# A change to a kernel

A Trainium2 kernel in raw Bass. Each change is traced through the code before it is run; then its result is given, and at the end why.

## The inputs

From the reference program:

~~~python
kernel_name = 'mk_gnn_resnorm_d1_gnn_r8_2c6a2f'
~~~

The reference program's inputs, by name, type and shape:

~~~text
x: float32 [6250, 128]
src: int32 [106250]
dst: int32 [106250]
edge_attr_128: float32 [106250, 128]
L0_gnn_W1_ni: float32 [128, 128]
L0_gnn_W1_nj: float32 [128, 128]
L0_gnn_W1_fij: float32 [128, 128]
L0_gnn_W1_node: float32 [128, 128]
L0_gnn_attn1: float32 [128]
L0_gnn_W2_ni: float32 [128, 128]
L0_gnn_W2_nj: float32 [128, 128]
L0_gnn_W2_fij: float32 [128, 128]
L0_gnn_W2_node: float32 [128, 128]
L0_gnn_attn2: float32 [128]
~~~

## The kernel

This version passes the check below. Parts that the changes do not touch are left out, as marked.

~~~python
import concourse.bass as bass
from concourse import mybir
from contextlib import ExitStack
N, E, D = 6250, 106250, 128
P = 128
# ... lines 6 to 12 stand in the diff
NT = CH * TC
NG = CH * GC
NS = -(-(N + P) // W)
NP = NS * W
XB = 3
BIG = 1e38
SLOPE = 0.2
# ... lines 20 to 28 stand in the diff
        self.uses_before = [(n - 1) * ((CH + XB - 1 - b) // XB) for b in range(XB)]
        self.dst_in = sem(f"dst_in{n}")
        self.xt_made = sem(f"xt_made{n}")
# ... lines 32 to 38 stand in the diff
        self.h1_made = sem(f"h1_made{n}")
        self.h1_stored = [sem(f"h1_stored{n}_{g}") for g in range(GS)] if h1_out is not None else None
        self.soft_pe = sem(f"soft_pe{n}")
        self.soft_dve = sem(f"soft_dve{n}")
        self.soft_act = sem(f"soft_act{n}")
        self.a_made = sem(f"a_made{n}")
        self.num_made = sem(f"num_made{n}")
        self.num_added = sem(f"num_added{n}")
        self.dve_step = sem(f"dve_step{n}")
class Parts:
    def __init__(self, sem, name):
        self.high = sem(f"{name}_high")
        self.rest = sem(f"{name}_rest")
        self.middle = sem(f"{name}_middle")
        self.low = sem(f"{name}_low")
        self.stored = [sem(f"{name}_stored{q}") for q in range(4)]
class Steps:
    def __init__(self, eng, sem):
        self.eng, self.sem, self.base, self.k = eng, sem, 0, 0
# ... lines 58 to 61 left out
def above(eng, sem, value):
    if not isinstance(value, int) or value > 0:
        eng.wait_ge(sem, value)
def program(nc, eT, xT, xrows, idxC, dstT, dstC, dst8, ends, w_fij1, w_ni1, w_nj1, w_node1, attn1,
            w_fij2, w_ni2, w_nj2, w_node2, attn2, out):
# ... lines 67 to 74 stand in the diff
    relrow = nc.dram_tensor("relrow", [NG, W], bf16, kind="Internal").ap()
    relrow_g = nc.dram_tensor("relrow_g", [NG, W], bf16, kind="Internal").ap()
    ctx = ExitStack()
    with ctx:
        def sb(name, shape, dt=f32):
            return ctx.enter_context(nc.sbuf_tensor(name, shape, dt))
        def pb(name):
            return ctx.enter_context(nc.psum_tensor(name, [P, W], f32))
        def sem(name):
            return ctx.enter_context(nc.semaphore(name))
        ident = sb("ident", [P, P])
# ... lines 86 to 92 stand in the diff
        attn = sb("attn", [P, 2])
        attn_at = sb("attn_at", [P, 2, 2 * TC - 1])
        FIJ, NI, NJ, NODE = 0, 1, 2, 3
        dst_rows = sb("dst_rows", [TC, P], i32)
        rel_col = sb("rel_col", [P, NT])
        fits = sb("fits", [1, 4], i32)
        span = sb("span", [1, NG])
# ... lines 100 to 105 stand in the diff
        penC = sb("penC", [1, NT + 1], bf16)
        penA = sb("penA", [1, NT + 1], bf16)
        penE = sb("penE", [1, NT + 1], bf16)
        edge_in = [sb(f"edge_in{g}", [P, W]) for g in range(GS)]
        window = [sb(f"window{g}", [P, 3 * TG, P], bf16) for g in range(GS)]
        rel_bc = [sb(f"rel_bc{g}", [P, W], bf16) for g in range(GS)]
        xsrc = [sb(f"xsrc{b}", [P, TC, 2 * P]) for b in range(XB)]
        idx_slot = [sb(f"idx_slot{b}", [P, TC], i32) for b in range(XB)]
        onehot = [sb(f"onehot{s}", [P, W], bf16) for s in range(2)]
        zc = [sb(f"zc{s}", [P, W]) for s in range(2)]
# ... lines 116 to 122 stand in the diff
        pen = sb("pen", [TC, P + 1])
        isF = sb("isF", [TC, P])
# ... lines 125 to 142 left out
        wcol = sb("wcol", [P, TC + 1])
        relc = sb("relc", [P, TC])
        zs = h1[0:2]
# ... lines 146 to 165 stand in the diff
        mv = sb("mv", [P, TG, 2])
        std = sb("std", [P, TG])
# ... lines 168 to 170 left out
        bZ = [pb("bZ0"), pb("bZ1")]
        bAG = [pb("bAG0"), pb("bAG1")]
# ... lines 173 to 185 left out
        rel_stored = sem("rel_stored")
        fits_made = sem("fits_made")
        attn_made = sem("attn_made")
# ... lines 189 to 196 stand in the diff
        p_ni_copied = sem("p_ni_copied")
        p_ni_stored = four("p_ni_stored")
        x_copied = sem("x_copied")
        p_parts = Parts(sem, "p")
        m_ht = sem("m_ht")
        m_h0 = sem("m_h0")
        m_zero = sem("m_zero")
        m_proj = sem("m_proj")
        m_parts = Parts(sem, "m")
# ... lines 206 to 220 left out
        rows4 = lambda t, m: t[bass.ds(m * W, W), :].rearrange("(b p) d -> p b d", p=P)
        slot_uses = [(NS + 3 - q) // 4 for q in range(4)]
# ... lines 223 to 230 left out
                body(m, m % 2, m % 4, m // 4)
        def reached(m, first):
# ... lines 233 to 266 stand in the diff
            sp.dma_start(idx_slot[0][:, :], idxC[0, :, :]).then_inc(idx_in[0], 16)
            sp.dma_start(dst8_t[:, :, :], dst8).then_inc(rel8_in, 16)
            sp.dma_start(base_all[:, :], ends[0:1, :].partition_broadcast(P)).then_inc(graph_in, 16)
            sp.dma_start(dst_col[:, :], dstT).then_inc(graph_in, 16)
            sp.dma_start(base_row[:, :], ends[0:1, :]).then_inc(graph_in, 16)
            sp.dma_start(last_row[:, :], ends[1:2, :]).then_inc(graph_in, 16)
            sp.dma_start(idx_slot[1][:, :], idxC[1, :, :]).then_inc(idx_in[1], 16)
            def slab_in(arrived, used):
                def body(m, s, q, t):
                    above(sp, used, m - 3)
                    sp.dma_start(slab[q], xT[:, bass.ds(m * W, W)]).then_inc(arrived[q], 16)
                return body
            def ni_out(m, q):
                sp.wait_ge(p_ni_copied, m + 1)
                sp.dma_start(rows4(x_table, m)[:, :, D:2 * D], part_ni[q]).then_inc(p_ni_stored[q], 16)
            slab_p = slab_in(p_in, p_made)
# ... lines 283 to 289 left out
            sp.wait_ge(rel8_made, 1)
            sp.dma_start(relrow.rearrange("(p a) w -> p (a w)", a=2),
# ... lines 292 to 307 stand in the diff
                        if g == GS - 1 and idx_to is not None:
                            sp.dma_start(idx_slot[idx_to][:, :], idxC[bass.ds(c + 2, 1), :, :].rearrange(
                                "o p t -> (o p) t")).then_inc(idx_in[idx_to], 16)
                        if g == GC - 2:
                            if isinstance(c, int) and c == 0:
                                if L.n == 2:
                                    sp.wait_ge(L1.soft_dve, CH * 6)
                            else:
                                sp.wait_ge(L.soft_dve, (c - 1) * 6 + 1)
                            sp.dma_start(dst_rows[:, :], dstC[bass.ds(c, 1), :, :].rearrange("o t p -> (o t) p")
                                         ).then_inc(L.dst_in, 16)
                        if L.h1_out is not None:
                            above(sp, L.h1_made, n - (GS - 1))
                        sp.dma_start(edge_in[q][:, :], L.edges_in[bass.ds(n, 1), :, :].rearrange(
                            "o p w -> (o p) w")).then_inc(L.loaded[q], 16)
# ... lines 323 to 341 stand in the diff
            def store_h1(L, n, q):
                sp.wait_ge(L.h1_made, n + 1)
                sp.dma_start(L.h1_out[bass.ds(n, 1), :, :].rearrange("o p w -> (o p) w"), h1[q][:, :]
                             ).then_inc(L.h1_stored[q], 16)
            def layer(L, narrow):
                chunk = load_layer(L, narrow)
# ... lines 348 to 355 left out
                if L.n == 1:
                    sp.wait_ge(L.z_made, NG)
                    for c in range(2):
                        sp.dma_start(idx_slot[c][:, :], idxC[c, :, :]).then_inc(idx_in[c], 16)
                if L.h1_out is not None:
                    for n in range(NG - GS, NG):
                        store_h1(L, n, n % GS)
                    for q in range(GS):
                        sp.wait_ge(L.h1_stored[q], 16 * (NG // GS))
            sp.wait_ge(fits_made, 1)
            fit = nc.sync.value_load(fits[0:1, 0:1], min_val=0, max_val=1)
            def either(L):
                with sp.If(fit == 1):
                    layer(L, True)
# ... lines 370 to 377 stand in the diff
                if rows is table_rows:
                    sp.wait_ge(m_ni_copied, m + 1)
                sp.dma_start(rows4(table, m), rows[q]).then_inc(stored[q], 16)
            slab_m = slab_in(m_in, m_h0)
            def middle(m, s, q, t):
                slab_m(m, s, q, t)
                if reached(m, 2):
                    rows_out(h0_table, table_rows, m_rows_copied, m_rows_stored, m - 2, (q - 2) % 4)
            sp.wait_ge(L1.num_made, CH // XB * XB * GC)
            slabs(sp, middle)
            for m in (NS - 2, NS - 1):
# ... lines 389 to 395 stand in the diff
                slab_e(m, s, q, t)
                if reached(m, 2):
                    rows_out(out, out_rows, e_out, e_stored, m - 2, (q - 2) % 4)
            sp.wait_ge(L2.num_made, CH // XB * XB * GC)
# ... lines 400 to 403 left out
            sp.dma_start(out[m * W:N, :], out_rows[q][0:N - m * W, 0, :]).then_inc(e_stored[q], 16)
            for q in range(4):
                sp.wait_ge(e_stored[q], 16 * slot_uses[q])
        @block.gpsimd
        def _(pool):
# ... lines 409 to 417 left out
            def layer(L):
                def chunk(c, b, again, rounds):
                    x_only = L.n == 1 and isinstance(c, int) and c == 0
                    table, width = (xrows, P) if x_only else (L.table, 2 * P)
                    pool.wait_ge(idx_in[b], (rounds + (L.uses_before[b] + 1)) * 16)
                    pool.sem_inc(pool_passed, 1)
                    for g in range(GC):
                        if again:
                            pool.wait_ge(L.num_made, (c - XB) * GC + g + 1)
                            pool.sem_inc(pool_passed, 1)
                        for i in range(g * TG, g * TG + TG):
                            pool.indirect_dma_start(
                                xsrc[b][:, i, 0:width], None, table,
                                bass.IndirectOffsetOnAxis(ap=idx_slot[b][:, i:i + 1], axis=0)
# ... lines 432 to 446 stand in the diff
                    for b in range(XB):
                        chunk(j * XB + (XB + b), b, True, j + 1)
                for c in range(XB + turns * XB, CH):
                    chunk(c, c % XB, True, c // XB)
# ... lines 451 to 457 stand in the diff
            for k, w in enumerate(consts):
                act.dma_start(wts[:, k, :], w).then_inc(const_in, 16)
            act.dma_start(attn[:, 0:1], attn1).then_inc(const_in, 16)
            act.dma_start(attn[:, 1:2], attn2).then_inc(const_in, 16)
            even = N // P * P
# ... lines 463 to 469 stand in the diff
            def layer(L):
                def slot(c, g, front, soft):
                    n, s = c * GC + g, g % 2
                    if soft and g == 3:
                        act.wait_ge(L.soft_dve, (c - 1) * 6 + 3)
                        nc.scalar.activation(aexp[:, :], seg[:, :], ACT.Exp)
                        nc.scalar.activation(ecar[0:1, 1:2], ecar[0:1, 0:1], ACT.Exp).then_inc(L.soft_act, 1)
# ... lines 477 to 485 stand in the diff
                        nc.scalar.copy(score_sb[:, :], bSC[0:TC, 0:P]).then_inc(L.score_copied, 1)
                    if L.n == 1 and isinstance(c, int) and c == 0 and g < GC - 1:
                        copy_rows(n + 1, 1 - s)
                def copy_rows(n, s):
                    act.wait_ge(L.xt_made, n + 1)
                    above(act, L.z_made, n - 1)
                    nc.scalar.copy(xsT[s][:, :], bXT[:, :]).then_inc(L.xt_copied, 1)
                def turn(c, front, soft):
                    for g in range(GC):
# ... lines 495 to 500 left out
                    turn(c, True, True)
                turn(CH - 1, True, True)
# ... lines 503 to 509 stand in the diff
                    above(act, m_rows_stored[u], w * 16)
                    nc.scalar.copy(table_rows[u][:, :, 0:P], (bXT, bX2)[s][:, :].rearrange("p (b d) -> p b d", d=P)
                                   ).then_inc(m_rows_copied, 1)
            slabs(act, middle)
            for m in range(NS, NS + 3):
                middle(m, m % 2, m % 4, m // 4)
            layer(L2)
            def end(m, s, q, t):
# ... lines 518 to 520 left out
                above(act, e_stored[q], t * 16)
                for b in range(TG):
                    last = nc.scalar.activation(out_rows[q][:, b, :], bAG[s][:, b * P:b * P + P], ACT.Identity,
                                                bias=shift[:, b:b + 1], scale=rstd[:, b:b + 1])
                last.then_inc(e_out, 1)
            slabs(act, end)
        @block.tensor
        def _(pe):
            mm, tp = nc.tensor.matmul, nc.tensor.transpose
            pe.wait_ge(const_made, 1)
            pe.wait_ge(const_in, 16 * 10)
            def project(m, s, q, t):
                pe.wait_ge(p_in[q], (t + 1) * 16)
                above(pe, p_parts.rest, m - 1)
                for b in range(TG):
                    mm(bAG[s][:, b * P:b * P + P], slab[q][:, b * P:b * P + P], wts[:, NJ, :],
                       start=True, stop=True)
                above(pe, p_ni_copied, m - 1)
                for b in range(TG):
                    last = mm(bZ[s][:, b * P:b * P + P], slab[q][:, b * P:b * P + P], wts[:, NI, :],
                              start=True, stop=True)
# ... lines 542 to 548 stand in the diff
                    above(pe, L.xt_copied, g)
                    for i in range(TG):
                        last = tp(bXT[:, i * P:i * P + P], xsrc[0][:, g * TG + i, 0:P], ident[:, :])
                    last.then_inc(L.xt_made, 1)
# ... lines 553 to 559 stand in the diff
                        pe.wait_ge(L.xt_copied, n + 1)
                        mm(bZ[s][:, :], ni, xsT[s][:, :], start=False, stop=False)
                    else:
                        uses = rounds + (L.uses_before[b] + 1)
                        pe.wait_ge(L.gathered[b][g], uses * (16 * TG))
                        for i in range(TG):
                            mm(bZ[s][:, i * P:i * P + P], xsrc[b][:, g * TG + i, P:2 * P], ident[:, :],
# ... lines 567 to 574 stand in the diff
                                mm(bZ[s][:, i * P:i * P + P], window[q][:, 3 * i + part, :],
                                   onehot[s][:, i * P:i * P + P], start=False, stop=False, skip_group_check=True)
                        last = mm(bZ[s][:, :], zero_row[:, :], onehot[s][0:1, :], start=False, stop=True)
                    last.then_inc(L.z_made, 1)
                def scores(c, g):
                    n, s = c * GC + g, g % 2
                    pe.wait_ge(L.f_made, n + 1)
                    if g == 0:
                        above(pe, L.score_copied, c)
                    for i in range(TG):
                        t = g * TG + i
                        last = mm(bSC[0:TC, 0:P], attn_at[:, L.n - 1, TC - 1 - t:2 * TC - 1 - t],
                                  fT[s][:, i * P:i * P + P], start=t == 0, stop=t == TC - 1)
# ... lines 588 to 602 stand in the diff
                    last.then_inc(L.num_made, 1)
                def ends_to_row(k, step, f, b):
                    pe.wait_ge(L.soft_dve, k * 6 + step)
# ... lines 606 to 608 left out
                def row_to_cols(k, step, cols, c_row, d_row):
                    pe.wait_ge(L.soft_dve, k * 6 + step)
                    pe.sem_inc(pe_passed, 1)
                    tp(cols[:, 0:1], c_row[0:1, 0:TC], ident[0:1, 0:1])
                    tp(cols[:, 1:2], d_row[0:1, 0:TC], ident[0:1, 0:1]).then_inc(L.soft_pe, 1)
                def weights_to_cols(k):
# ... lines 615 to 618 left out
                    mm(CCOL, ones[0:1, :], cfac[0:1, 0:1], start=True, stop=True).then_inc(L.soft_pe, 1)
# ... lines 620 to 662 left out
            def node_sum(made, used, node, m, s):
                above(pe, used, m - 1)
                mm(bZ[s][:, :], node, numT[:, bass.ds(m * W, W)], start=True, stop=True).then_inc(made, 1)
            def middle_rest(m, s):
                pe.wait_ge(m_h0, m + 1)
                above(pe, m_parts.rest, m - 1)
                for b in range(TG):
                    last = mm(bAG[s][:, b * P:b * P + P], zs[s][:, b * P:b * P + P], wts[:, 4 + NJ, :],
                              start=True, stop=True)
                last.then_inc(m_proj, 1)
# ... lines 673 to 678 left out
                for b in range(TG):
                    last = tp(bank[:, b * P:b * P + P], zs[s][:, b * P:b * P + P], ident[:, :])
                last.then_inc(m_rows, 1)
            def middle(m, s, q, t):
# ... lines 683 to 685 left out
            pe.wait_ge(L1.num_added, NG)
# ... lines 687 to 689 left out
            def end_rest(m, s):
                pe.wait_ge(e_y, m + 1)
                above(pe, e_out, m - 1)
                for b in range(TG):
                    last = tp(bAG[s][:, b * P:b * P + P], zs[s][:, b * P:b * P + P], ident[:, :])
                last.then_inc(e_rows, 1)
# ... lines 696 to 699 left out
            pe.wait_ge(L2.num_added, NG)
# ... lines 701 to 703 left out
        def _(dve):
            v = nc.vector
            step = Steps(dve, dve_pro)
            dve.wait_ge(rel8_in, 16)
            v.tensor_tensor(rel8[:, :, :], dst8_t[:, :, :], dst8_t[:, :, 0:1].broadcast_to((NT // 8, 8, P)),
                            ALU.subtract)
# ... lines 710 to 720 stand in the diff
            v.tensor_scalar(fits[0:1, 0:1], widest[0:1, :], WIN - 0.5, None, ALU.is_lt).then_inc(fits_made, 1)
            v.memset(cont[:, :], 0.0)
            v.memset(whole[:, :], 0.0)
            v.memset(keepA[:, :], 0.0)
            step(v.memset(keepE[:, :], 0.0))
            v.tensor_tensor(cont[0:1, 1:NT], base_row[0:1, 1:NT], last_row[0:1, 0:NT - 1], ALU.is_equal)
            step(v.tensor_tensor(whole[0:1, 0:NT], base_row[0:1, :], last_row[0:1, :], ALU.is_equal))
            v.tensor_tensor(keepA[0:1, 1:NT + 1], cont[0:1, 1:NT + 1], whole[0:1, 0:NT], ALU.mult)
            step(v.tensor_tensor(keepE[0:1, :], cont[0:1, :], whole[0:1, :], ALU.mult))
            v.tensor_scalar(penC[0:1, :], cont[0:1, :], BIG, -BIG, ALU.mult, ALU.add)
# ... lines 731 to 738 stand in the diff
                    above(dve, p_ni_stored[q], t * 16)
                    v.tensor_copy(part_ni[q], bZ[s][:, :].rearrange("p (b d) -> p b d", d=P)
                                  ).then_inc(p_ni_copied, 1)
                dve_parts(dve, p_parts, m, q, t, 0)
# ... lines 743 to 748 left out
            dve.wait_ge(fits_made, 1)
            fit = v.value_load(fits[0:1, 0:1], min_val=0, max_val=1)
# ... lines 751 to 757 stand in the diff
                        tuple(cols(dst_col).shape)), ALU.subtract)
                v.memset(rowC[:, :], -BIG)
                v.memset(sumC[:, :], 0.0)
                v.memset(sumD[:, :], 0.0)
                step(v.memset(rowD[:, :], -BIG))
                def masks(k):
                    dve.wait_ge(L.dst_in, (k + 1) * 16)
                    d = dst_rows[:, :]
                    v.tensor_tensor(keep[:, 1:P], d[:, 1:P], d[:, 0:P - 1], ALU.is_equal)
                    v.tensor_tensor(isF[:, :], d, d[:, 0:1].broadcast_to((TC, P)), ALU.is_equal)
                    step(v.tensor_tensor(isL[:, :], d, d[:, P - 1:P].broadcast_to((TC, P)), ALU.is_equal))
                    v.tensor_scalar(pen[:, 1:P], keep[:, 1:P], BIG, -BIG, ALU.mult, ALU.add)
                    v.tensor_scalar(penF[:, :], isF[:, :], BIG, -BIG, ALU.mult, ALU.add)
# ... lines 771 to 776 left out
                def chain(k, at, ends_f, ends_b, from_before, row, back, pa, pe_, pc, op0, op1, last):
                    dve.wait_ge(L.soft_pe, k * 5 + at - 1)
# ... lines 779 to 788 left out
                    v.tensor_tensor_scan(back[0:1, TC - 2::-1], u3[0:1, TC - 2::-1],
                                         u2[0:1, TC - 2::-1], last, op0, op1).then_inc(L.soft_dve, 1)
                def subtract_maxima(k):
# ... lines 792 to 797 left out
                    v.tensor_tensor(seg[:, :], score_sb[:, :], seg[:, :], ALU.subtract).then_inc(L.soft_dve, 1)
                def row_sums(k):
                    dve.wait_ge(L.soft_act, k + 1)
                    v.tensor_tensor_scan(scanF[:, :], keep[:, 0:P], aexp[:, :], 0.0, ALU.mult, ALU.add)
                    step(v.tensor_tensor_scan(scanB[:, ::-1], keep[:, P:0:-1], aexp[:, ::-1], 0.0, ALU.mult, ALU.add))
                    step(v.tensor_tensor(seg[:, :], scanF[:, :], aexp[:, :], ALU.subtract))
                    v.tensor_tensor(seg[:, :], seg[:, :], scanB[:, :], ALU.add).then_inc(L.soft_dve, 1)
                def normalise(k):
                    dve.wait_ge(L.soft_pe, k * 5 + 4)
                    dve.wait_ge(L.soft_dve, k * 6 + 5)
                    step(v.tensor_copy(cd[:, :], SCD))
                    step(v.scalar_tensor_tensor(seg[:, :], isF[:, :], cd[:, 0:1], seg[:, :], ALU.mult, ALU.add))
                    step(v.scalar_tensor_tensor(seg[:, :], isL[:, :], cd[:, 1:2], seg[:, :], ALU.mult, ALU.add))
                    step(v.reciprocal(cfac[0:1, 0:1], seg[0:1, 0:1]))
# ... lines 812 to 818 stand in the diff
                    step(v.reciprocal(rcol[:, :], TCOL))
                    step(v.tensor_tensor(wcol[:, 0:TC], ACOL, rcol[:, :], ALU.mult))
                def rescale(base):
                    col = numT[:, bass.ds(base, 1)]
# ... lines 823 to 841 stand in the diff
                    dve.wait_ge(L.num_made, n + 1)
                    for i, node in enumerate(nodes):
                        w = WIN if narrow else P
                        win = numT[:, bass.ds(node, w)]
                        ins = v.tensor_tensor(win, win, bAG[g % 2][:, i * P:i * P + w], ALU.add)
                        if i < len(nodes) - 1:
                            step(ins)
# ... lines 849 to 851 left out
                def first_nodes(row, at, count):
                    _, vals = nc.values_load_multi_w_load_instructions(
                        row[0:1, bass.ds(at, count)], engines=(DVE_,), min_val=0, max_val=N,
                        skip_runtime_bounds_check_because=SORTED)
                    return vals
                def one_hot(c, g):
                    n, s, q = c * GC + g, g % 2, g % GS
                    dve.wait_ge(L.loaded[q], (c * (GC // GS) + g // GS + 1) * ready)
                    above(dve, L.z_made, n - 1)
                    v.tensor_scalar(onehot[s][:, :], rel_bc[q][:, :], (iota_win if narrow else iota_col)[:, 0:1], None,
                                    ALU.is_equal).then_inc(L.onehot_made, 1)
                def turn(c, front, soft, agg):
# ... lines 864 to 870 left out
                    for g in range(GC):
# ... lines 872 to 874 left out
                        if soft:
# ... lines 876 to 887 left out
                            if g == 5:
                                dve.wait_ge(L.soft_dve, (c - 1) * 6 + 4)
                                chain(c - 1, 4, SEND_F, SEND_B, ecar[0:1, 1:2], sumC, sumD, keepA, keepE, cont,
                                      ALU.mult, ALU.add, 0.0)
                            if g == 6:
                                normalise(c - 1)
                        if agg:
                            if not (early and g == 0):
# ... lines 896 to 919 stand in the diff
                with dve.Fori(0, CH - 4) as j:
                    step.base = j * STEPS[narrow] + start
                    turn(j + 3, True, True, True)
                assert step.k == STEPS[narrow], step.k
                step.base, step.k = 0, start + (CH - 4) * STEPS[narrow]
# ... lines 925 to 927 left out
                add_sums(NG - 1, 1, first_nodes(group_row, NG - TG, TG)[TG - 1])
# ... lines 929 to 934 left out
            def middle(m, s, q, t):
                if not isinstance(m, int) or m < NS:
                    dve.wait_ge(m_in[q], (t + 1) * 16)
                    dve.wait_ge(m_ht, m + 1)
                    above(dve, m_rows, m - 1)
                    v.scalar_tensor_tensor(zs[s][:, :], bZ[s][:, :], 0.0, slab[q], ALU.max, ALU.add
                                           ).then_inc(m_h0, 1)
                if reached(m, 1) and not (isinstance(m, int) and m > NS):
                    k, s1, u, w = back(m, q, t, 1)
                    dve.wait_ge(m_rows, k + 1)
                    above(dve, m_rows_stored[u], w * 16)
                    v.tensor_copy(table_rows[u][:, :, P:2 * P], (bSC, bSM)[s1][:, :].rearrange(
                        "p (b d) -> p b d", d=P)).then_inc(m_ni_copied, 1)
                dve_parts(dve, m_parts, m, q, t, 1)
            slabs(dve, middle)
# ... lines 950 to 956 stand in the diff
                dve.wait_ge(e_in[q], (t + 1) * 16)
                dve.wait_ge(e_ht, m + 1)
                above(dve, e_rows, m - 1)
                v.scalar_tensor_tensor(zs[s][:, :], slab[q], 2.0, bZ[s][:, :], ALU.mult, ALU.add
                                       ).then_inc(e_y, 1)
            def moments(m, s):
                order.base, order.k = m * END_STEPS, 0
                dve.wait_ge(e_rows, m + 1)
                for b in range(TG):
                    last = v.bn_stats(stats[:, b, :], bAG[s][:, b * P:b * P + P])
                order(last)
                dve.sem_inc(dve_passed, 1)
                for b in range(TG):
                    last = v.bn_aggr(mv[:, b, :], stats[:, b, :])
                order(last)
                v.tensor_scalar(std[:, :], mv[:, :, 1], EPS, None, ALU.add).then_inc(e_var, 1)
                above(dve, e_out, m)
                dve.wait_ge(e_std, m + 1)
                order(v.reciprocal(rstd[:, :], std[:, :]))
                v.scalar_tensor_tensor(shift[:, :], mv[:, :, 0], -1.0, rstd[:, :], ALU.mult, ALU.mult
# ... lines 977 to 980 left out
                    moments(m - 1, 1 - s)
# ... lines 982 to 988 stand in the diff
    from concourse import mybir as _mybir
# ... lines 990 to 994 left out
    ep = NT * P
    srcp = np.concatenate([src, np.zeros(ep - E, src.dtype)])
    dstp = np.concatenate([dst, np.full(ep - E, N, dst.dtype)])
    edgep = np.concatenate([edges, np.zeros((ep - E, D), edges.dtype)])
    xp = np.concatenate([x, np.zeros((NP - N, D), x.dtype)])
# ... lines 1000 to 1021 left out
~~~

## The check

Each version is built for the chip and then run in the instruction-level simulator with its race detector on. The run must end, and the outputs must be finite and agree with the reference within bounds. A version can fail by a data race, a semaphore race, a deadlock, NaN or inf, wrong values, a read of memory that it has not written, or a refusal by the build. The simulator fills memory that was never written with NaN and refuses most reads of bytes that still belong to an earlier tile.

## Change 1, to the kernel above

~~~diff
--- before.py
+++ after.py
@@ -6,7 +6,7 @@
 TG = 4
 GC = 8
 GS = 4
-WIN = 64
+WIN = 42
 TC = TG * GC
 W = TG * P
 CH = -(-E // (TC * P))
@@ -20,9 +20,9 @@
 EPS = 1e-5
 SORTED = "dst lies in [0, N], its padding at N"
 class Layer:
-    def __init__(self, sem, gathered, n, edges_in, proj_hl, proj_m, table, h1_out):
+    def __init__(self, sem, gathered, n, edges_in, proj, table, h1_out):
         self.n = n
-        self.edges_in, self.proj_hl, self.proj_m = edges_in, proj_hl, proj_m
+        self.edges_in, self.proj = edges_in, proj
         self.table, self.h1_out = table, h1_out
         self.loaded = [sem(f"loaded{n}_{g}") for g in range(GS)]
         self.gathered = gathered
@@ -32,7 +32,7 @@
         self.xt_copied = sem(f"xt_copied{n}")
         self.onehot_made = sem(f"onehot_made{n}")
         self.z_made = sem(f"z_made{n}")
-        self.z_copied = sem(f"z_copied{n}")
+        self.z_scaled = sem(f"z_scaled{n}")
         self.f_made = sem(f"f_made{n}")
         self.score_made = sem(f"score_made{n}")
         self.score_copied = sem(f"score_copied{n}")
@@ -67,8 +67,7 @@
     f32, bf16, i32 = mybir.dt.float32, mybir.dt.bfloat16, mybir.dt.int32
     ALU, ACT = mybir.AluOpType, mybir.ActivationFunctionType
     PE_, DVE_, SP_ = mybir.EngineType.PE, mybir.EngineType.DVE, mybir.EngineType.SP
-    projHL = [nc.dram_tensor(f"projHL{n}", [NP, 2 * D], bf16, kind="Internal").ap() for n in (1, 2)]
-    projM = [nc.dram_tensor(f"projM{n}", [NP, D], bf16, kind="Internal").ap() for n in (1, 2)]
+    proj = [nc.dram_tensor(f"proj{n}", [NP, 3 * D], bf16, kind="Internal").ap() for n in (1, 2)]
     x_table = nc.dram_tensor("x_table", [NP, 2 * D], f32, kind="Internal").ap()
     h0_table = nc.dram_tensor("h0_table", [NP, 2 * D], f32, kind="Internal").ap()
     h1T = nc.dram_tensor("h1T", [NG, P, W], f32, kind="Internal").ap()
@@ -86,7 +85,6 @@
         iota_row = sb("iota_row", [P, P])
         iota_col = sb("iota_col", [P, 1])
         iota_win = sb("iota_win", [P, 1])
-        win_off = sb("win_off", [P, 1])
         ones = sb("ones", [P, P])
         zero_row = sb("zero_row", [1, P], bf16)
         wts = sb("wts", [P, 8, P])
@@ -100,6 +98,7 @@
         widest = sb("widest", [1, 1])
         base_row = sb("base_row", [1, NT], i32)
         group_row = sb("group_row", [1, NG], i32)
+        part_row = sb("part_row", [1, NG], i32)
         cont = sb("cont", [1, NT + 1], bf16)
         keepA = sb("keepA", [1, NT + 1], bf16)
         keepE = sb("keepE", [1, NT + 1], bf16)
@@ -116,7 +115,6 @@
         h1 = [sb(f"h1_{s}", [P, W]) for s in range(GS)]
         fT = [sb(f"fT{s}", [P, W]) for s in range(2)]
         amat = [sb(f"amat{s}", [P, TG, P]) for s in range(2)]
-        apair = [a[:, :, :].rearrange("p i (h j) -> p (i h) j", j=WIN) for a in amat]
         numT = sb("numT", [P, NP])
         score_sb = sb("score_sb", [TC, P])
         keep = sb("keep", [TC, P + 1])
@@ -146,20 +144,18 @@
         flat1 = xsrc[1][:, :, :].rearrange("p b d -> p (b d)")
         flat2 = xsrc[2][:, :, :].rearrange("p b d -> p (b d)")
         slab = [flat2[:, q * W:(q + 1) * W] for q in range(4)]
-        part_hl = [flat2[:, (4 + q) * W:(5 + q) * W].bitcast(bf16)
-                   .rearrange("p (b h d) -> p b h d", h=2, d=P) for q in range(4)]
-        part_ni = [flat2[:, (8 + q) * W:(9 + q) * W].rearrange("p (b d) -> p b d", d=P) for q in range(4)]
-        part_m = [h1[2 + q // 2][:, q % 2 * (W // 2):(q % 2 + 1) * (W // 2)].bitcast(bf16)
-                  .rearrange("p (b d) -> p b d", d=P) for q in range(4)]
+        part_ni = [flat2[:, (4 + q) * W:(5 + q) * W].rearrange("p (b d) -> p b d", d=P) for q in range(4)]
+        part = [flat2[:, 8 * W + q * (3 * W // 2):8 * W + (q + 1) * (3 * W // 2)].bitcast(bf16)
+                .rearrange("p (b h d) -> p b h d", h=3, d=P) for q in range(4)]
         rest = amat
         xsT = [a[:, :, :].rearrange("p i j -> p (i j)") for a in amat]
-        dst8_t = flat1[0:NT // 8, 0:8 * P].bitcast(i32).rearrange("p (a e) -> p a e", e=P)
-        rel8 = flat1[0:NT // 8, 8 * P:12 * P].bitcast(bf16).rearrange("p (a e) -> p a e", e=P)
-        rel8g = flat1[0:NT // 8, 12 * P:16 * P].bitcast(bf16).rearrange("p (a w) -> p a w", w=W)
-        last_row = flat1[0:1, 16 * P:16 * P + NT].bitcast(i32)
-        whole = flat1[0:1, 24 * P:24 * P + NT + 1]
-        dst_col = flat2[:, 12 * W:12 * W + NT].bitcast(i32)
-        base_all = flat2[:, 12 * W + NT:12 * W + 2 * NT].bitcast(i32)
+        dst8_t = numT[0:NT // 8, 0:8 * P].bitcast(i32).rearrange("p (a e) -> p a e", e=P)
+        rel8 = numT[0:NT // 8, 8 * P:12 * P].bitcast(bf16).rearrange("p (a e) -> p a e", e=P)
+        rel8g = numT[0:NT // 8, 12 * P:16 * P].bitcast(bf16).rearrange("p (a w) -> p a w", w=W)
+        last_row = numT[0:1, 16 * P:16 * P + NT].bitcast(i32)
+        whole = numT[0:1, 24 * P:24 * P + NT + 1]
+        dst_col = numT[:, 32 * P:32 * P + NT].bitcast(i32)
+        base_all = numT[:, 40 * P:40 * P + NT].bitcast(i32)
         table_rows = [flat1[:, 2 * q * W:2 * (q + 1) * W].rearrange("p (b d) -> p b d", d=2 * P) for q in range(4)]
         out_rows = [flat1[:, q * W:(q + 1) * W].rearrange("p (b d) -> p b d", d=P) for q in range(4)]
         stats = sb("stats", [P, TG, 6])
@@ -189,8 +185,8 @@
         rel_made = sem("rel_made")
         dve_pro = sem("dve_pro")
         gathered = [[sem(f"gathered{b}_{g}") for g in range(GC)] for b in range(XB)]
-        L1 = Layer(sem, gathered, 1, eT, projHL[0], projM[0], x_table[0:N, :], h1T)
-        L2 = Layer(sem, gathered, 2, h1T, projHL[1], projM[1], h0_table[0:N, :], None)
+        L1 = Layer(sem, gathered, 1, eT, proj[0], x_table[0:N, :], h1T)
+        L2 = Layer(sem, gathered, 2, h1T, proj[1], h0_table[0:N, :], None)
         four = lambda name: [sem(f"{name}{q}") for q in range(4)]
         p_in, m_in, e_in = four("p_in"), four("m_in"), four("e_in")
         p_made = sem("p_made")
@@ -233,34 +229,33 @@
             return not isinstance(m, int) or m >= first
         def back(m, q, t, by):
             return m - by, (q - by) % 2, (q - by) % 4, t if q >= by else t - 1
-        def act_parts(act, made, parts, table_hl, table_m, m, q, t, lag):
+        def act_parts(act, made, parts, table, m, q, t, lag):
             if reached(m, lag) and not (isinstance(m, int) and m >= NS + lag):
                 k, s, u, w = back(m, q, t, lag)
                 act.wait_ge(made, k + 1)
-                above(act, parts.stored[u], w * 32)
-                nc.scalar.copy(part_hl[u][:, :, 0, :], bAG[s][:, :].rearrange("p (b d) -> p b d", d=P)
+                above(act, parts.stored[u], w * 16)
+                nc.scalar.copy(part[u][:, :, 0, :], bAG[s][:, :].rearrange("p (b d) -> p b d", d=P)
                                ).then_inc(parts.high, 1)
             if reached(m, lag + 1) and not (isinstance(m, int) and m >= NS + lag + 1):
                 k, s, u, w = back(m, q, t, lag + 1)
                 act.wait_ge(parts.rest, k + 1)
-                nc.scalar.copy(part_m[u], rest[s][:, :, :]).then_inc(parts.middle, 1)
+                nc.scalar.copy(part[u][:, :, 1, :], rest[s][:, :, :]).then_inc(parts.middle, 1)
             if reached(m, lag + 2):
                 k, s, u, w = back(m, q, t, lag + 2)
                 act.wait_ge(parts.low, k + 1)
-                act.dma_start(rows4(table_hl, k), part_hl[u].rearrange("p b h d -> p b (h d)")
+                act.dma_start(rows4(table, k), part[u].rearrange("p b h d -> p b (h d)")
                               ).then_inc(parts.stored[u], 16)
-                act.dma_start(rows4(table_m, k), part_m[u]).then_inc(parts.stored[u], 16)
         def dve_parts(dve, parts, m, q, t, lag):
             if reached(m, lag) and not (isinstance(m, int) and m >= NS + lag):
                 k, s, u, w = back(m, q, t, lag)
                 above(dve, parts.low, k - 1)
                 dve.wait_ge(parts.high, k + 1)
                 nc.vector.tensor_tensor(rest[s][:, :, :], bAG[s][:, :].rearrange("p (b d) -> p b d", d=P),
-                                        part_hl[u][:, :, 0, :], ALU.subtract).then_inc(parts.rest, 1)
+                                        part[u][:, :, 0, :], ALU.subtract).then_inc(parts.rest, 1)
             if reached(m, lag + 1):
                 k, s, u, w = back(m, q, t, lag + 1)
                 dve.wait_ge(parts.middle, k + 1)
-                nc.vector.tensor_tensor(part_hl[u][:, :, 1, :], rest[s][:, :, :], part_m[u], ALU.subtract
+                nc.vector.tensor_tensor(part[u][:, :, 2, :], rest[s][:, :, :], part[u][:, :, 1, :], ALU.subtract
                                         ).then_inc(parts.low, 1)
         @block.sync
         def _(sp):
@@ -292,16 +287,15 @@
                          rel8.rearrange("p a e -> p (a e)")).then_inc(rel_stored, 16)
             sp.dma_start(relrow_g.rearrange("(p a) w -> p (a w)", a=2),
                          rel8g.rearrange("p a e -> p (a e)")).then_inc(rel_stored, 16)
-            sp.wait_ge(rel_stored, 32)
             def load_layer(L, narrow):
-                def first_nodes(row, at, count):
+                def first_nodes(row, at, count, most):
                     _, first = nc.values_load_multi_w_load_instructions(
-                        row[0:1, bass.ds(at, count)], engines=(SP_,), min_val=0, max_val=N,
+                        row[0:1, bass.ds(at, count)], engines=(SP_,), min_val=0, max_val=most,
                         skip_runtime_bounds_check_because=SORTED)
                     return first
                 def chunk(c, idx_to):
                     if narrow:
-                        first = first_nodes(group_row, c * GC, GC)
+                        first = first_nodes(part_row, c * GC, GC, 3 * N)
                     for g in range(GC):
                         n, q = c * GC + g, g % GS
                         above(sp, L.z_made, n - (GS - 1))
@@ -323,19 +317,15 @@
                         if narrow:
                             sp.dma_start(rel_bc[q][:, :], relrow_g[bass.ds(n, 1), :].partition_broadcast(P)
                                          ).then_inc(L.loaded[q], 16)
-                            sp.dma_start(window[q][0:WIN, 0:2, :].rearrange("p h d -> p (h d)"),
-                                         L.proj_hl[bass.ds(first[g], WIN), :]).then_inc(L.loaded[q], 16)
-                            sp.dma_start(window[q][WIN:2 * WIN, 0, :], L.proj_m[bass.ds(first[g], WIN), :]
-                                         ).then_inc(L.loaded[q], 16)
+                            sp.dma_start(window[q][:, 0, :], L.proj.rearrange("n (h d) -> (n h) d", h=3)[
+                                bass.ds(first[g], P), :]).then_inc(L.loaded[q], 16)
                         else:
-                            first = first_nodes(base_row, n * TG, TG)
+                            first = first_nodes(base_row, n * TG, TG, N)
                             sp.dma_start(rel_bc[q][:, :], relrow[bass.ds(n, 1), :].partition_broadcast(P)
                                          ).then_inc(L.loaded[q], 16)
                             for i in range(TG):
-                                sp.dma_start(window[q][:, 3 * i:3 * i + 2, :].rearrange("p h d -> p (h d)"),
-                                             L.proj_hl[bass.ds(first[i], P), :]).then_inc(L.loaded[q], 16)
-                                sp.dma_start(window[q][:, 3 * i + 2, :], L.proj_m[bass.ds(first[i], P), :]
-                                             ).then_inc(L.loaded[q], 16)
+                                sp.dma_start(window[q][:, 3 * i:3 * i + 3, :].rearrange("p h d -> p (h d)"),
+                                             L.proj[bass.ds(first[i], P), :]).then_inc(L.loaded[q], 16)
                         if L.h1_out is not None and not (isinstance(c, int) and n < GS):
                             store_h1(L, n - GS, q)
                 return chunk
@@ -370,8 +360,9 @@
                 with sp.Else():
                     layer(L, False)
             for q in range(4):
-                sp.wait_ge(p_parts.stored[q], 32 * slot_uses[q])
+                sp.wait_ge(p_parts.stored[q], 16 * slot_uses[q])
             sp.wait_ge(graph_in, 16 * 4)
+            sp.wait_ge(rel_stored, 32)
             either(L1)
             def rows_out(table, rows, copied, stored, m, q):
                 sp.wait_ge(copied, m + 1)
@@ -389,7 +380,7 @@
                 rows_out(h0_table, table_rows, m_rows_copied, m_rows_stored, m, m % 4)
             for q in range(4):
                 sp.wait_ge(m_rows_stored[q], 16 * slot_uses[q])
-                sp.wait_ge(m_parts.stored[q], 32 * slot_uses[q])
+                sp.wait_ge(m_parts.stored[q], 16 * slot_uses[q])
             either(L2)
             slab_e = slab_in(e_in, e_y)
             def end(m, s, q, t):
@@ -432,15 +423,13 @@
                             ).then_inc(L.gathered[b][g], 16)
                 for c in range(XB):
                     if L.n == 1 and c == 1:
-                        pool.wait_ge(rel_stored, 32)
                         pool.wait_ge(x_copied, 32)
                         for q in range(4):
                             pool.wait_ge(p_ni_stored[q], 16 * slot_uses[q])
                     if L.n == 1 and c == 2:
-                        pool.wait_ge(L.onehot_made, 1)
                         pool.wait_ge(p_made, NS)
                         for q in range(4):
-                            pool.wait_ge(p_parts.stored[q], 32 * slot_uses[q])
+                            pool.wait_ge(p_parts.stored[q], 16 * slot_uses[q])
                     chunk(c, c, False, 0)
                 turns = (CH - XB) // XB
                 with pool.Fori(0, turns) as j:
@@ -451,7 +440,7 @@
             layer(L1)
             for q in range(4):
                 pool.wait_ge(m_rows_stored[q], 16 * slot_uses[q])
-                pool.wait_ge(m_parts.stored[q], 32 * slot_uses[q])
+                pool.wait_ge(m_parts.stored[q], 16 * slot_uses[q])
             layer(L2)
         @block.scalar
         def _(act):
@@ -463,7 +452,7 @@
             act.dma_start(x_table[0:even, 0:D], xrows[0:even, :]).then_inc(x_copied, 16)
             act.dma_start(x_table[even:N, 0:D], xrows[even:N, :]).then_inc(x_copied, 16)
             def project(m, s, q, t):
-                act_parts(act, p_made, p_parts, projHL[0], projM[0], m, q, t, 0)
+                act_parts(act, p_made, p_parts, proj[0], m, q, t, 0)
             slabs(act, project)
             for m in (NS, NS + 1):
                 project(m, m % 2, m % 4, m // 4)
@@ -477,9 +466,7 @@
                     if front:
                         act.wait_ge(L.z_made, n + 1)
                         above(act, L.f_made, n - 1)
-                        if L.h1_out is not None:
-                            above(act, L.h1_made, n - 1)
-                        nc.scalar.copy(zc[s][:, :], bZ[s][:, :]).then_inc(L.z_copied, 1)
+                        nc.scalar.mul(zc[s][:, :], bZ[s][:, :], SLOPE).then_inc(L.z_scaled, 1)
                     if g == 0 and soft:
                         act.wait_ge(L.score_made, c * GC)
                         above(act, L.soft_dve, (c - 1) * 6 - 3)
@@ -503,7 +490,7 @@
                 turn(CH, False, True)
             layer(L1)
             def middle(m, s, q, t):
-                act_parts(act, m_proj, m_parts, projHL[1], projM[1], m, q, t, 1)
+                act_parts(act, m_proj, m_parts, proj[1], m, q, t, 1)
                 if reached(m, 1) and not (isinstance(m, int) and m > NS):
                     k, s, u, w = back(m, q, t, 1)
                     act.wait_ge(m_rows, k + 1)
@@ -542,7 +529,7 @@
                 last.then_inc(p_made, 1)
             slabs(pe, project)
             def layer(L, narrow):
-                ready = 64 if narrow else 160
+                ready = 48 if narrow else 96
                 fij, ni = wts[:, (L.n - 1) * 4 + FIJ, :], wts[:, (L.n - 1) * 4 + NI, :]
                 def transposed_rows(g):
                     pe.wait_ge(L.gathered[0][g], 16 * TG)
@@ -553,7 +540,7 @@
                 def z_sum(c, g, b, rounds):
                     x_only = L.n == 1 and isinstance(c, int) and c == 0
                     n, s, q = c * GC + g, g % 2, g % GS
-                    above(pe, L.z_copied, n - 1)
+                    above(pe, L.f_made if L.h1_out is None else L.h1_made, n - 1)
                     pe.wait_ge(L.loaded[q], (c * (GC // GS) + g // GS + 1) * ready)
                     mm(bZ[s][:, :], fij, edge_in[q][:, :], start=True, stop=False)
                     if x_only:
@@ -567,8 +554,7 @@
                                       start=False, stop=False, is_transpose=True, skip_group_check=True)
                     pe.wait_ge(L.onehot_made, n + 1)
                     if narrow:
-                        mm(bZ[s][:, :], window[q][:, 0, :], onehot[s][:, :], start=False, stop=False)
-                        last = mm(bZ[s][:, :], window[q][0:WIN, 1, :], onehot[s][0:WIN, :], start=False, stop=True)
+                        last = mm(bZ[s][:, :], window[q][:, 0, :], onehot[s][:, :], start=False, stop=True)
                     else:
                         for i in range(TG):
                             for part in range(3):
@@ -588,15 +574,12 @@
                     last.then_inc(L.score_made, 1)
                 def partial(k, g, b):
                     n, s = k * GC + g, g % 2
-                    if narrow:
-                        pe.wait_ge(L.a_made, k * (GC // 2) + g // 2 + 1)
-                    else:
-                        pe.wait_ge(L.a_made, n + 1)
+                    pe.wait_ge(L.a_made, n + 1)
                     above(pe, L.num_added, n - 1)
                     for i in range(TG):
                         rows = xsrc[b][:, g * TG + i, 0:P]
                         if narrow:
-                            last = mm(bAG[s][:, 0:WIN], rows, apair[g // 2 % 2][:, g % 2 * TG + i, :],
+                            last = mm(bAG[s][:, 0:WIN], rows, amat[s][:, i, 0:WIN],
                                       start=i == 0, stop=i == TG - 1)
                         else:
                             last = mm(bAG[s][:, i * P:i * P + P], rows, amat[s][:, i, :], start=True, stop=True)
@@ -710,11 +693,11 @@
             by_group = dst8_t[:, :, :].rearrange("p (a i) e -> p a (i e)", a=2)
             v.tensor_tensor(rel8g[:, :, :], by_group, by_group[:, :, 0:1].broadcast_to((NT // 8, 2, W)),
                             ALU.subtract).then_inc(rel8_made, 1)
-            v.memset(numT[:, :], 0.0)
             v.memset(keep[:, :], 0.0)
             step(v.memset(pen[:, :], 0.0))
             dve.wait_ge(graph_in, 16 * 4)
             v.tensor_copy(group_row[0:1, :], base_row[0:1, ::TG])
+            v.tensor_scalar(part_row[0:1, :], base_row[0:1, ::TG], 3, None, ALU.mult)
             v.memset(fits[:, :], 0)
             step(v.tensor_tensor(span[0:1, :], last_row[0:1, TG - 1::TG], base_row[0:1, ::TG], ALU.subtract))
             step(v.tensor_reduce(widest[0:1, :], span[0:1, :], mybir.AxisListType.X, ALU.max))
@@ -731,8 +714,9 @@
             v.tensor_scalar(penA[0:1, :], keepA[0:1, :], BIG, -BIG, ALU.mult, ALU.add)
             step(v.tensor_scalar(penE[0:1, :], keepE[0:1, :], BIG, -BIG, ALU.mult, ALU.add))
             dve.wait_ge(iota_made, 4)
-            step(v.tensor_scalar(win_off[:, :], iota_col[:, :], WIN - 0.5, -float(WIN), ALU.is_gt, ALU.mult))
-            step(v.tensor_tensor(iota_win[:, :], iota_col[:, :], win_off[:, :], ALU.add))
+            thirds = amat[0][:, 0, 0:WIN]
+            step(v.tensor_scalar(thirds, iota_row[:, 1:WIN + 1], 3.0, iota_col[:, 0:1], ALU.mult, ALU.is_le))
+            step(v.tensor_reduce(iota_win[:, :], thirds, mybir.AxisListType.X, ALU.add))
             def project(m, s, q, t):
                 if not isinstance(m, int) or m < NS:
                     dve.wait_ge(p_made, m + 1)
@@ -751,7 +735,7 @@
             def layer(L, narrow):
                 one = L.h1_out is not None
                 step = Steps(dve, L.dve_step)
-                ready = 64 if narrow else 160
+                ready = 48 if narrow else 96
                 cols = lambda a: a[:, :].rearrange("p (n i) -> p n i", i=TG if narrow else 1)
                 if L.n == 1:
                     v.tensor_tensor(cols(rel_col), cols(dst_col), cols(base_all)[:, :, 0:1].broadcast_to(
@@ -812,7 +796,7 @@
                     v.tensor_tensor(cfac[0:1, 0:1], sumC[0:1, 0:1], cfac[0:1, 0:1], ALU.mult
                                     ).then_inc(L.soft_dve, 1)
                 def weight_cols(k):
-                    above(dve, L.a_made, k * (GC // 2 if narrow else GC))
+                    above(dve, L.a_made, k * GC)
                     dve.wait_ge(L.soft_pe, k * 5 + 5)
                     v.tensor_copy(relc[:, :], rel_col[:, bass.ds(k * TC, TC)])
                     v.tensor_copy(wcol[:, TC:TC + 1], CCOL)
@@ -823,19 +807,12 @@
                     step(v.tensor_scalar(col, col, wcol[:, TC:TC + 1], None, ALU.mult))
                 def weighted_onehot(k, g):
                     n, s = k * GC + g, g % 2
-                    if narrow:
-                        a, both = apair[g // 2 % 2], (P, 2 * TG, WIN)
-                        of = lambda cols: cols[:, g * TG:(g + 2) * TG].unsqueeze(2).broadcast_to(both)
-                        above(dve, L.num_made, n - 2)
-                        step(v.tensor_tensor(a, iota_row[:, 0:WIN].unsqueeze(1).broadcast_to(both), of(relc),
-                                             ALU.is_equal))
-                        v.tensor_tensor(a, a, of(wcol), ALU.mult).then_inc(L.a_made, 1)
-                        return
+                    width = WIN if narrow else P
                     above(dve, L.num_made, n - 1)
                     for i in range(TG):
                         t = g * TG + i
-                        last = v.tensor_scalar(amat[s][:, i, :], iota_row[:, :], relc[:, t:t + 1], wcol[:, t:t + 1],
-                                               ALU.is_equal, ALU.mult)
+                        last = v.tensor_scalar(amat[s][:, i, 0:width], iota_row[:, 0:width], relc[:, t:t + 1],
+                                               wcol[:, t:t + 1], ALU.is_equal, ALU.mult)
                     last.then_inc(L.a_made, 1)
                 def add_sums(n, g, node=None):
                     nodes = [node] if narrow else first_nodes(base_row, n * TG, TG)
@@ -896,24 +873,22 @@
                                 add_sums((c - 2) * GC + g - 1, (g - 1) % 2, nodes[g])
                             if g == 0:
                                 rescale(nodes[1])
-                            if not narrow:
-                                weighted_onehot(c - 2, g)
-                            elif g % 2 == 1 and g < GC - 1:
-                                weighted_onehot(c - 2, g + 1)
+                            weighted_onehot(c - 2, g)
                         if soft and g == GC - 1:
                             weight_cols(c - 1)
-                            if narrow:
-                                weighted_onehot(c - 1, 0)
                         if front:
-                            dve.wait_ge(L.z_copied, n + 1)
+                            dve.wait_ge(L.z_scaled, n + 1)
                             above(dve, L.score_made, n - 1)
-                            v.scalar_tensor_tensor(fT[s][:, :], zc[s][:, :], SLOPE, zc[s][:, :], ALU.mult, ALU.max
-                                                   ).then_inc(L.f_made, 1)
+                            v.tensor_tensor(fT[s][:, :], bZ[s][:, :], zc[s][:, :], ALU.max).then_inc(L.f_made, 1)
                             if one:
                                 above(dve, L.h1_stored[q], (c * (GC // GS) + g // GS) * 16)
-                                v.scalar_tensor_tensor(h1[q][:, :], zc[s][:, :], 0.0, edge_in[q][:, :],
+                                v.scalar_tensor_tensor(h1[q][:, :], bZ[s][:, :], 0.0, edge_in[q][:, :],
                                                        ALU.max, ALU.add).then_inc(L.h1_made, 1)
                 one_hot(0, 0)
+                if L.n == 1:
+                    dve.wait_ge(rel_stored, 32)
+                    v.memset(numT[:, :], 0.0).then_inc(m_zero, 1)
+                    dve.wait_ge(m_zero, 1)
                 for c in range(3):
                     turn(c, True, c >= 1, c >= 2)
                 start, step.k = step.k, 0
@@ -950,7 +925,7 @@
             for m in (NS, NS + 1):
                 middle(m, m % 2, m % 4, m // 4)
             v.memset(numT[:, :], 0.0).then_inc(m_zero, 1)
-            dve.wait_ge(m_zero, 1)
+            dve.wait_ge(m_zero, 2)
             either(L2)
             order = Steps(dve, e_dve)
             def y_sum(m, s, q, t):
@@ -982,7 +957,7 @@
             slabs(dve, end)
             moments(NS - 1, (NS - 1) % 2)
 END_STEPS = 3
-STEPS = {True: 22, False: 42}
+STEPS = {True: 18, False: 42}
 def kernel(**inputs):
     import numpy as np
     import concourse.bacc as bacc
~~~

### Trace

1. The hunks in order.
   - WIN goes from 64 to 42.
   - Layer takes one `proj`, and `z_scaled` replaces `z_copied`.
   - The DRAM tables merge into `proj` [6656, 384].
   - `win_off` is dropped, `part_row` [1, 208] is added, and `apair` is dropped.
   - `part` moves into flat2. The start-up tiles move into numT.
   - act_parts and dve_parts write thirds of `part`, with one store of 16.
   - SP's `rel_stored` wait moves; the narrow window becomes one DMA, each wide one also one DMA.
   - Stored counts go from 32 to 16, and two pool waits go.
   - ACT scales z, and PE waits on f_made/h1_made.
   - `ready` becomes 48/96. The narrow sum is one matmul, and partial uses `amat`.
   - The numT memset moves. `iota_win` is a reduction.
   - The weighted one-hots are per group, DVE reads bZ, `m_zero` counts to 2, and STEPS is 18.

2. Sizes: CH = 26, NT = 832, NG = 208, NS = 13, NP = 6656. Do the numT aliases overlap? In fp32 columns: dst8_t 0–1023, rel8 1024–1535, rel8g 1536–2047, last_row 2048–2879, whole 3072–3904, dst_col 4096–4927, base_all 5120–5951. They are disjoint and below 6656. 104 partitions hold the 8-row tiles.

3. `part` slot q starts at 8W + q*768 and is 768 fp32 = 1536 bf16 = 4*3*128. The last ends at 14W, while flat2 has 8192 = 16W. slab takes 0–4W and part_ni 4W–8W, so nothing overlaps.

4. Can the moved memset destroy a tile still needed? DVE itself reads dst_col and base_all for rel_col earlier in `layer`, and `step(v.memset(rowD...))` stands between. The DMA readers are the two stores of rel8 and rel8g, which signal `rel_stored` up to 32. `dve.wait_ge(rel_stored, 32)` precedes `v.memset(numT[:, :], 0.0)`. last_row and whole are read only in the stepped prologue. The arriving DMAs were covered by rel8_in and graph_in 64. The old early memset, which would have clobbered the tiles, is removed.

5. Is numT zero before use? The first rescale is at c = 2, after `dve.wait_ge(m_zero, 1)`. The later memset raises it to 2 and the wait is `m_zero, 2`. The old value 1 would pass early there; the new one does not. Both branches of either(L1) contain the code, and one runs.

6. Removed pool waits. `rel_stored` guarded tiles formerly in flat1, and `onehot_made` guarded dst_col in flat2. Both sets left xsrc. For chunk 2, slab is guarded by `p_made, NS`, part_ni by p_ni_stored at c = 1, and part by `16 * slot_uses[q]`. One store per use matches: slots 4, 3, 3, 3 give 64, 48, 48, 48.

7. SP's wait on rel_stored now stands before either(L1), ahead of the first relrow_g read. fits_made does not depend on it. part_row is written before the stepped chain that ends in fits_made, and SP waits for that.

8. Parts. ACT waits stored[u] ≥ w*16 before it writes third 0. The middle copy and the DVE low subtraction follow in the same slot through rest, middle and low. The store waits low k+1. rest[s] is protected by `above(dve, parts.low, k - 1)`: low k-2 comes after ACT read that rest. In the middle phase, `slab_m` begins after num_made 192, so chunk 23, the last user of xsrc[2], is finished. PE's num_added wait holds back the later writes.

9. Window rows. The view `(n h) d` starts at 3*first with 128 rows, so partition p holds node first + floor(p/3), part p%3. The largest row is 18750 + 128 = 18878, under 19968, and all 13 slabs write every proj row. iota_win: thirds compares 3j ≤ p for j = 1..42, and the sum is floor(p/3). p = 0 gives 0, p = 125 gives 41, p = 127 gives 42. Partitions 126 and 127 would hold an incomplete node 42; can rel be 42? `WIN - 0.5` = 41.5 limits the span to 41, so no. If a group were wider, the wide branch takes over.

10. Is the reduction legal and ordered? It waits iota_made 4; one immediate and one [P, 1] scalar, fp32; amat[0] has no earlier user. The tile width is WIN and iota_row 1:43 exists. Both operations are stepped.

11. Counts. Narrow: edge 16 + rel 16 + window 16 = 48. Wide: 32 + 4*16 = 96. PE and DVE agree. The wide DMA copies 384 columns into 3*128.

12. bZ. ACT reads bZ[s] after z_made n+1, and DVE reads it after z_scaled n+1, so the two do not meet in the bank. Does ACT's next read of the bank, n+2, meet DVE's h1 read of n? That needs z_made n+3, and PE writes n+2 only after h1_made ≥ n+1 (layer 1) or f_made ≥ n+1 (layer 2). The last reader is covered in each layer. zc[s] is rewritten after f_made n-1; h1 no longer reads zc. max(z, 0.2z) is the leaky form. DVE has only one PSUM operand.

13. Does the tighter wait close a cycle? PE at n needs h1 of n-2. That needs h1_stored of n-6, stored by SP in slot n-2, which waits z_made n-5 and h1_made n-5. All are earlier slots. The score_made wait for fT of n-2 asks for n-3, i.e. scores through n-4, also earlier.

14. Weighted one-hots. At n, DVE waits num_made n-1, so partial n-2 has read amat[s]; PE waits a_made n+1. weight_cols(k) waits k*8, and with k = c-1 at g = 7 the call for (c-2, 7) has just brought a_made to (c-1)*8. xsT shares amat, but ACT writes it only at c = 0, while DVE begins at c = 2. Partial reads columns 0:42 of amat and add_sums reads bAG 0:42, both written.

15. STEPS. The old narrow turn made stepped one-hots at g = 1, 3, 5 plus one after weight_cols, which is 4. 22 - 4 = 18, as set. The wide 42 is unchanged.

16. Space. part_row adds 832 bytes a partition and win_off goes. The total cannot be formed exactly from the printed allocations. The growth is small.

17. Remaining boundary: L2's first bZ writes, where n = 0 and 1 carry no wait on either semaphore. PE's own start into layer(L2) is in left-out lines. Old and new thresholds are both vacuous for those two groups, so the diff changes no ordering there.

18. Weighing. No fault was found. The riskiest new access is the numT memset over tiles that DMAs still read, closed by `dve.wait_ge(rel_stored, 32)`. Next is DVE's direct read of bZ, closed by PE's choice of h1_made or f_made. The forecast is a pass, with some doubt from left-out lines and the unseen space total.

Verdict before the run: it passes the check (chance of passing: 84 in 100).

### Result

The version passed the check. It also gave the right result on a Trainium2 chip.

## Why change 1 passed

A near version failed with a data race:

~~~text
RaceCondition: Single-core race (core 0)
WRITE(relc) without proper synchronization with prior op READ(relc) which is DVE instruction #252, but this WRITE is only synchronized with DVE instructions through #251.
Prior Instruction I-19910 : DVE TensorScalarPtr wait:S[num_made1]>=6 out=[dt.float32@amat1_set:[[512, 128], [1, 42]]] in=[dt.float32@iota_row_set:[[128, 128], [1, 42]], dt.float32@relc_set+28:[[32, 128], [1, 1]], dt.float32@wcol_set+28:[[33, 128], [1, 1]]] op0=AluOpType.is_equal reverse0=False op1=AluOpType.mult reverse1=False apply_transpose=False is_tensor_scalar_addr=False is_scalar_tensor_tensor=False is_tensor_tensor_scan=False negate_second_output=False 
[cut]
~~~

From that version to this one:

~~~diff
--- before.py
+++ after.py
@@ -797,4 +797,5 @@
                                     ).then_inc(L.soft_dve, 1)
                 def weight_cols(k):
+                    above(dve, L.a_made, k * GC)
                     dve.wait_ge(L.soft_pe, k * 5 + 5)
                     v.tensor_copy(relc[:, :], rel_col[:, bass.ds(k * TC, TC)])
@@ -887,5 +888,4 @@
                 if L.n == 1:
                     dve.wait_ge(rel_stored, 32)
-                    dve.wait_ge(L.z_made, 1)
                     v.memset(numT[:, :], 0.0).then_inc(m_zero, 1)
                     dve.wait_ge(m_zero, 1)
~~~

The easiest place to break is the reuse of `relc` and `wcol` by two DVE instructions in a row. At `g == GC - 1` the turn now calls `weighted_onehot(c - 2, g)`, whose four `tensor_scalar` instructions read `relc[:, t:t + 1]` and `wcol[:, t:t + 1]`. Then `weight_cols(c - 1)` overwrites both tiles.

The line `above(dve, L.a_made, k * GC)` keeps this right. With k = c - 1, the last increment by group 7 of chunk c - 2 brings `a_made` to (c - 1) * 8, which is exactly the threshold. The wait therefore holds the copy until all one-hots of the earlier chunk are complete.

The near version lacks that line. Its message names the pair: a WRITE of `relc` against DVE #252, a READ at `relc_set+28` that writes 42 columns of `amat1_set` after `num_made1` >= 6. That is n = 7, t = 28, the first one-hot of group 7 in chunk 0, so the write is `weight_cols(1)`, where the missing wait would be for 8. The wait on `soft_pe` does not cover these reads, since the write was synchronized only through #251.

The deciding rule behind the message: the checker wants a covering wait or an explicit drain between one DVE instruction's read and a later DVE instruction's overwrite of the same bytes, even though both are on one engine. The extra `z_made` wait in the near version plays no part in that pair. Whether the near version would go wrong on a chip is not run.

The trace in hindsight. The forecast was right. Step 14 decided it: "weight_cols(k) waits k*8", met when group 7 of the previous chunk brings `a_made` to (c - 1) * 8. It gave the count but did not name `relc` as the tile protected, and step 18 ranked the numT memset and the bZ read as riskier.

Recounted values agree: 192 for `num_made`, 18878 against 19968 rows, 18 steps, 48 and 96 for `ready`, and slots of 64, 48, 48, 48.

Step 4 leaned on `step`, whose body is left out, and step 17 on the left-out start of PE's layer. The run settles the build's space doubt of step 16 and shows no checker fault at those places.

To carry over. When a change regroups the instructions that read a shared scalar tile, recount the completion semaphore that the next overwrite of that tile waits on, even if reader and writer are on the same engine. The threshold must include the last reader issued just before the overwrite.
